# A change to a kernel

A Trainium2 kernel in raw Bass. Each change is traced through the code before it is run; then its result is given, and at the end why.

## The inputs

From the reference program:

~~~python
kernel_name = 'mk_recurrent_d1_jaxref_r8_b58ba0'
_drawn_inputs = setup_inputs
def setup_inputs(seed: int=0):
    np.random.seed(seed)
    _w = jnp.asarray
    def _L0_attn_setup():
        import jax, jax.numpy as jnp
        import numpy as np
        EMBED_DIM = 256
        NUM_HEADS = 32
        HEAD_DIM = EMBED_DIM // NUM_HEADS
        BATCH = 2
        SEQ_LEN = 256
        key = jax.random.key(seed)
        ks = jax.random.split(key, 5)
        scale = 1.0 / np.sqrt(EMBED_DIM)
        x = jax.random.normal(ks[0], (BATCH, SEQ_LEN, EMBED_DIM), dtype=jnp.float32)
        Wq = jax.random.normal(ks[1], (EMBED_DIM, EMBED_DIM), dtype=jnp.float32) * scale
        Wk = jax.random.normal(ks[2], (EMBED_DIM, EMBED_DIM), dtype=jnp.float32) * scale
        Wv = jax.random.normal(ks[3], (EMBED_DIM, EMBED_DIM), dtype=jnp.float32) * scale
        Wo = jax.random.normal(ks[4], (EMBED_DIM, EMBED_DIM), dtype=jnp.float32) * scale
        return {'x': x, 'Wq': Wq, 'Wk': Wk, 'Wv': Wv, 'Wo': Wo}
    _L0_attn_in = _L0_attn_setup()
    def _L0_ffn_setup():
        import jax, jax.numpy as jnp
        import numpy as np
        N_GROUP = 8
        TOPK_GROUP = 3
        TOP_K = 6
        ROUTED_SCALE = 1.0
        key = jax.random.key(seed)
        ks = jax.random.split(key, 8)
        B, S, H, I, E = (2, 256, 256, 128, 32)
        SI = 2 * I
        s = 0.02
        return {'hidden_states': jax.random.normal(ks[0], (B, S, H), jnp.float32), 'gate_weight': jax.random.normal(ks[1], (E, H), jnp.float32) * s, 'w1': jax.random.normal(ks[2], (E, I, H), jnp.float32) * s, 'w2': jax.random.normal(ks[3], (E, H, I), jnp.float32) * s, 'w3': jax.random.normal(ks[4], (E, I, H), jnp.float32) * s, 'sw1': jax.random.normal(ks[5], (SI, H), jnp.float32) * s, 'sw2': jax.random.normal(ks[6], (H, SI), jnp.float32) * s, 'sw3': jax.random.normal(ks[7], (SI, H), jnp.float32) * s}
    _L0_ffn_in = _L0_ffn_setup()
    _d = {'L0_attn_x': _L0_attn_in['x'], 'L0_attn_Wq': _L0_attn_in['Wq'], 'L0_attn_Wk': _L0_attn_in['Wk'], 'L0_attn_Wv': _L0_attn_in['Wv'], 'L0_attn_Wo': _L0_attn_in['Wo'], 'L0_ffn_gate_weight': _L0_ffn_in['gate_weight'], 'L0_ffn_w1': _L0_ffn_in['w1'], 'L0_ffn_w2': _L0_ffn_in['w2'], 'L0_ffn_w3': _L0_ffn_in['w3'], 'L0_ffn_sw1': _L0_ffn_in['sw1'], 'L0_ffn_sw2': _L0_ffn_in['sw2'], 'L0_ffn_sw3': _L0_ffn_in['sw3']}
    _x0 = _d['L0_attn_x']
    _d['L0_attn_x'] = jax.random.normal(jax.random.fold_in(jax.random.key(seed), 1), (8, 512, 256), dtype=_x0.dtype)
    del _x0
    return _d
def setup_inputs(seed=0):
    import zlib
    import numpy as np
    out = dict(_drawn_inputs(seed))
    spreads = {}
    factors = {'L0_attn_Wq': 7.196,
     'L0_attn_Wk': 7.267,
     'L0_attn_Wv': 7.167,
     'L0_attn_Wo': 7.189,
     'L0_ffn_gate_weight': 8.0,
     'L0_ffn_w1': 8.0,
     'L0_ffn_w2': 8.0,
     'L0_ffn_w3': 8.0,
     'L0_ffn_sw1': 7.606,
     'L0_ffn_sw2': 7.551,
     'L0_ffn_sw3': 7.53}
    for name, (base, spread) in spreads.items():
        noise = np.random.default_rng([zlib.crc32(name.encode()), seed]).standard_normal(out[name].shape)
        drawn = base * np.exp(spread * noise) if base else spread * noise
        out[name] = jnp.asarray(drawn.astype(out[name].dtype))
    for name, factor in factors.items():
        out[name] = (out[name] * factor).astype(out[name].dtype)
    return out
~~~

## The kernel

This version passes the check below. Parts that the changes do not touch are left out, as marked.

~~~python
from contextlib import ExitStack
import numpy as np
import concourse.bass as bass
from concourse import mybir
ALU = mybir.AluOpType
ACT = mybir.ActivationFunctionType
F32 = mybir.dt.float32
BF16 = mybir.dt.bfloat16
F16 = mybir.dt.float16
I32 = mybir.dt.int32
AX_X = mybir.AxisListType.X
P = 128
B, S, H = 8, 512, 256
T = B * S
TILES = T // P
TB = S // P
HC = H // P
E, I, SI = 32, 128, 256
GROUPS, TOP_GROUPS, TOP_K = 8, 3, 6
PER_GROUP = E // GROUPS
# ... lines 21 to 27 stand in the diff
ROW = H + EXTRA
C_WEIGHT, C_TOKEN, C_SLOT = H, H + E, H + E + 1
LAST_RING = 4
WEXP = HC * 2 * I + H
# ... lines 32 to 47 stand in the diff
    if not item.static:
        eng.sem_inc(waited, 1)
def rolled(eng, total, unroll, peel, body):
    for c in range(peel):
        body(Item(0, c, unroll))
# ... lines 53 to 71 stand in the diff
    loop_to = (total - most) // unroll * unroll
    for s in range(-most, loop_from):
        step(0, s)
# ... lines 75 to 81 stand in the diff
    with ExitStack() as ctx:
        def sb(name, shape, dt=F32):
            return ctx.enter_context(nc.sbuf_tensor(name, shape, dt))
        def sem(name):
            return ctx.enter_context(nc.semaphore(name))
# ... lines 87 to 90 left out
        acc_d = [nc.dram_tensor(f"acc{k}_d", [T + P, H], F32).ap() for k in range(ACCS)]
# ... lines 92 to 95 left out
        s_all = sb("s_all", [P, TILES * H])
# ... lines 97 to 102 left out
        def chunks(v, c=HC):
            return v.rearrange("p (c n) -> p c n", c=c)
        disp, xn, xnT = zip(*[(chunks(carve(TB * ROW), TB), chunks(carve(TB * H), TB), chunks(carve(HC * S)))
                              for _ in range(2)])
        raw_last = early[:, 0:EB * WEXP]
# ... lines 108 to 111 left out
        pad = sb("pad", [P, ROW])
        ident = sb("ident", [P, P])
        tri = sb("tri", [P, P], BF16)
        ones = sb("ones", [P, P], BF16)
        work = sb("work", [P, 9 * 512 + 2 * 1024])
        def part(at, n, c=None):
            return chunks(work[:, at:at + n], c) if c else work[:, at:at + n]
        g_s, a_s, p_s, r_s, m_s = (part(512 * k, 512, HC) for k in range(5))
        silu_s = [part(2560 + 512 * k, 512) for k in range(2)]
        hT_s = part(3584, 1024, HC)
# ... lines 122 to 132 stand in the diff
        gs, ggt, geq, gpref, gsel = (carve(gfull) for _ in range(5))
        expd = shifted
        cnt_et, inc_et, pos, wts = gt, eq, pref, scores
        sel16 = sb("sel16", [P, full], BF16)
        restart = sb("restart", [P, full])
        restart4 = sb("restart4", [P, full])
# ... lines 139 to 153 left out
        w_off, w_col, w_row = tables
# ... lines 155 to 157 left out
        def last(k):
            return w_all[:, k * TB * H:(k + 1) * TB * H]
        accs_l = [[last((ACCS + 2) * k + n) for k in range(LAST_RING)] for n in range(ACCS)]
        g_l, o_l = ([last((ACCS + 2) * k + ACCS + n) for k in range(LAST_RING)] for n in range(2))
        ps = ctx.enter_context(nc.psum_tensor("ps", [P, 8, 512], F32))
        s_waited_dve, s_waited_pool, s_waited_sp = (sem(f"s_waited_{e}") for e in ("dve", "pool", "sp"))
        s_const = sem("s_const")
# ... lines 165 to 170 stand in the diff
        s_stats = sem("s_stats")
        s_ln = sem("s_ln")
        s_var = sem("s_var")
        s_std = sem("s_std")
        s_xn = sem("s_xn")
# ... lines 176 to 183 left out
        s_sel = sem("s_sel")
        s_cnt = sem("s_cnt")
        s_pos = sem("s_pos")
# ... lines 187 to 192 left out
        s_g_ps, s_a_ps, s_s_ps, s_r_ps, s_m_ps = (sem(f"s_{n}_ps") for n in "gasrm")
        s_g, s_a, s_p, s_r, s_m = (sem(f"s_{n}") for n in "gaprm")
        s_ab_ps = sem("s_ab_ps")
        s_silu = sem("s_silu")
# ... lines 197 to 199 left out
        s_at_ps = sem("s_at_ps")
        s_at = sem("s_at")
# ... lines 202 to 206 left out
        s_zero = sem("s_zero")
        s_slot = sems("s_slot", SLOT_RING)
        s_eT_ps, s_eab_ps, s_ehT_ps, s_ey_ps = (sem(n) for n in ("s_eT_ps", "s_eab_ps", "s_ehT_ps", "s_ey_ps"))
        s_eThi, s_eT, s_esilu, s_eh = (sem(n) for n in ("s_eThi", "s_eT", "s_esilu", "s_eh"))
        s_ehThi, s_ehT, s_ey = (sem(n) for n in ("s_ehThi", "s_ehT", "s_ey"))
        s_add = sems("s_add", SLOT_RING)
        s_xl = sem("s_xl")
        s_fin = sems("s_fin", LAST_RING)
        s_sum, s_gate, s_sg, s_o = (sem(n) for n in ("s_sum", "s_gate", "s_sg", "s_o"))
        s_out = sems("s_out", LAST_RING)
        def weights_of(b, low):
            return w16[:, bass.ds(b.n * (EB * 2 * WEXP), EB * 2 * WEXP)].rearrange(
                "p (e c) -> p e c", e=EB)[:, :, low * WEXP:(low + 1) * WEXP]
        def raw_weights(b, last):
            v = raw_last if last else w_all[:, bass.ds((b.n + 1) * (EB * WEXP), EB * WEXP)]
            return v.rearrange("p (e c) -> p e c", e=EB)
        block = ctx.enter_context(nc.Block())
        ENG = mybir.EngineType
        @block.sync
        def _(sp):
            for b in range(B):
                sp.dma_start(s_all[:, b * TB * H:(b + 1) * TB * H].rearrange("p (t c) -> p t c", c=H),
                             x_b[b]).then_inc(s_x[b], 16)
            def rows(b):
                sp.wait_ge(s_xn, b.n * TB + TB)
                settle(sp, s_waited_sp, b)
                if b.behind(2):
                    sp.wait_ge(s_disp[b.slot], b.rounds(16 * TB * TOP_K))
                sp.dma_start(disp[b.slot][:, :, 0:H], xn[b.slot]).then_inc(s_rows[b.slot], 16)
# ... lines 236 to 242 stand in the diff
                    sp.dma_start(table_d[k].rearrange("(c p) -> p c", p=P), table[:, k, :]).then_inc(s_table_d, 16)
            sp.wait_ge(s_table_d, 48)
            for k in range(3):
                sp.dma_start(tables[k][:, 1:1 + 2 * P], table_d[k:k + 1, :]).then_inc(s_tables, 16)
            sp.wait_ge(s_tables, 48)
            for k in range(2):
                sp.wait_ge(s_disp[k], 16 * TOP_K * TILES // 2)
            sp.wait_ge(s_pads, 32)
            sp.wait_ge(s_at, 2 * B)
            for k in range(2):
                sp.wait_ge(s_acc0[k], 16 * (B // 2))
            def load_slots(t, row):
# ... lines 255 to 269 stand in the diff
                for dst, src in zip(accs_l, acc_b):
                    sp.dma_start(dst[b.slot].rearrange("p (t c) -> p t c", c=H), src[b.n]).then_inc(s_fin[b.slot], 16)
            def store_out(b):
                sp.wait_ge(s_o, b.n + 1)
                sp.dma_start(out_b[b.n], o_l[b.slot].rearrange("p (t c) -> p t c", c=H)).then_inc(s_out[b.slot], 16)
            for c in range(LAST_RING):
                load_last(Item(0, c, LAST_RING))
            for c in range(B - LAST_RING):
                sp.wait_ge(s_gate, c + 1)
# ... lines 279 to 282 left out
            for k in range(LAST_RING):
                sp.wait_ge(s_out[k], 16 * (B // LAST_RING))
        @block.gpsimd
        def _(pool):
            pool.memset(ident[:], 0.0).then_inc(s_const, 1)
            pool.memset(pad[:], 0.0).then_inc(s_const, 1)
            pool.memset(tri[:], 1.0).then_inc(s_const, 1)
            pool.memset(ones[:], 1.0).then_inc(s_const, 1)
            for k in range(2):
                pool.memset(disp[k][:, :, C_TOKEN:ROW], 0.0).then_inc(s_const, 1)
            for r in (restart, restart4, restart8):
                pool.memset(r[:], 1.0).then_inc(s_const, 1)
            pool.iota(token_i[:], pattern=[[P, TB]], base=0, channel_multiplier=1).then_inc(s_const, 1)
            pool.iota(tile_i[:], pattern=[[P, 2]], base=0, channel_multiplier=1).then_inc(s_const, 1)
            pool.iota(first_i[:], pattern=[[REGION, E]], base=P + 1, channel_multiplier=0).then_inc(s_const, 1)
            pool.wait_ge(s_const, 12)
            pool.affine_select(out=ident[:], in_=ident[:], compare_op=ALU.not_equal, fill=1.0,
                               base=0, pattern=[[-1, P]], channel_multiplier=1).then_inc(s_const, 1)
            pool.iota(pad[:, C_TOKEN:C_TOKEN + 1].bitcast(I32), pattern=[[0, 1]], base=T, channel_multiplier=1).then_inc(s_const, 1)
            pool.affine_select(out=tri[:], in_=tri[:], compare_op=ALU.is_gt, fill=0.0,
                               base=0, pattern=[[1, P]], channel_multiplier=-1).then_inc(s_const, 1)
            for r, n in ((restart, E), (restart4, TB), (restart8, GROUPS)):
                pool.memset(r[:].rearrange("p (t e) -> p t e", e=n)[:, :, 0:1], 0.0).then_inc(s_const, 1)
            def scatter_rows(b):
                pool.wait_ge(s_rows[b.slot], b.rounds(16) + 16)
                pool.wait_ge(s_extra, b.n + 1)
                settle(pool, s_waited_pool, b)
                for t in range(TB):
                    for k in range(TOP_K):
                        at = disp[b.slot][:, t, C_SLOT + k:C_SLOT + k + 1].bitcast(I32)
                        pool.indirect_dma_start(slots_d[:, :], bass.IndirectOffsetOnAxis(ap=at, axis=0),
                                                disp[b.slot][:, t, :], None, bounds_check=SLOTS - 1,
                                                oob_is_err=False).then_inc(s_disp[b.slot], 16)
            rolled(pool, B, 2, 0, scatter_rows)
            pool.wait_ge(s_zero, 16 * ACCS)
            def add_rows(t):
                if t.behind(ACCS):
                    pool.wait_ge(s_add[(t.slot - ACCS) % SLOT_RING], t.rounds(16, back=ACCS) + 16)
                pool.wait_ge(s_ey, t.n + 1)
# ... lines 322 to 328 stand in the diff
                pool.wait_ge(s_gate, b.n + 1)
                pool.tensor_tensor(g_l[b.slot], g_l[b.slot], s_all[:, bass.ds(b.n * (TB * H), TB * H)],
                                   ALU.mult).then_inc(s_sg, 1)
            rolled(pool, B, LAST_RING, 0, gate)
        @block.scalar
        def _(act):
# ... lines 335 to 338 left out
            def root(b):
                act.wait_ge(s_var, b.n + 1)
                act.activation(std[:], var[:], ACT.Sqrt).then_inc(s_std, 1)
            def turned(b):
                for n in range(2):
# ... lines 344 to 370 stand in the diff
                    act.wait_ge(s_y_ps, b.n * 2 + n + 1)
                    act.activation(y_s[b.slot][:, 2 * n:2 * n + 2, :],
                                   ps[:, 6 + n, :].rearrange("p (t c) -> p t c", c=H), ACT.Copy).then_inc(s_y, 1)
                act.wait_ge(s_r_ps, b.n + 1)
# ... lines 375 to 404 stand in the diff
                    act.wait_ge(s_eab_ps, t.n - 1)
                act.wait_ge(s_eT_ps, t.n + 1)
                act.activation(xT[t.slot % 2][:, 0], chunks(ps[:, t.slot % 2, 0:H]), ACT.Copy, scale=X_UP).then_inc(s_eThi, 1)
            def silu(t):
                if t.behind(2):
                    act.wait_ge(s_eh, t.n - 1)
                act.wait_ge(s_eab_ps, t.n + 1)
                act.activation(silu_e[t.slot % 2], ps[:, 2 + t.slot % 2, 0:I], ACT.Silu,
                               scale=1.0 / (X_UP * W_UP)).then_inc(s_esilu, 1)
            def turned_hidden(t):
                act.wait_ge(s_ehT_ps, t.n + 1)
                if t.behind(2):
                    act.wait_ge(s_ey_ps, t.n - 1)
# ... lines 418 to 427 stand in the diff
            def gate(b):
                act.wait_ge(s_sum, b.n * (ACCS - 1) + ACCS - 1)
                if b.behind(LAST_RING):
                    act.wait_ge(s_o, b.n - LAST_RING + 1)
                act.activation(g_l[b.slot], accs_l[0][b.slot], ACT.Silu).then_inc(s_gate, 1)
            rolled(act, B, LAST_RING, LAST_RING, gate)
        @block.tensor
        def _(pe):
            pe.wait_ge(s_const, 18)
            pe.wait_ge(s_gw, 16)
# ... lines 438 to 445 stand in the diff
                                              xn[b.slot][:, 2 * n + t, c * P:(c + 1) * P], ident[:])
                    mm.then_inc(s_xt_ps, 1)
                if b.behind(1):
                    pe.wait_ge(s_h, b.n * HC - 1)
                for t in range(TB):
                    if t % 2 == 0:
                        pe.wait_ge(s_xt, b.n * 2 + t // 2 + 1)
                    for c in range(HC):
# ... lines 454 to 459 stand in the diff
                        mm = pe.matmul(ps[:, bank, m * H:(m + 1) * H], lhs[:, k, m * P:(m + 1) * P], rhs[:, k, :],
                                       start=(k == 0), stop=(k == HC - 1))
                mm.then_inc(done, 1)
            def shared_up(b, m):
                for w in range(2):
                    for k in range(HC):
                        mm = pe.matmul(ps[:, 4 + 2 * m + w, :], sw13[:, w, k, m * P:(m + 1) * P], xnT[b.slot][:, k, :],
                                       start=(k == 0), stop=(k == HC - 1))
                mm.then_inc(s_ab_ps, 1)
            def by_tile(b, bank, lhs, rhs, done):
                for n in range(2):
                    for t in range(2):
                        for k in range(HC):
                            at = (2 * n + t) * P
# ... lines 474 to 476 left out
            def batch(b, more=True):
                xb = xn[b.slot]
                if b.behind(1):
                    pe.wait_ge(s_m, b.n)
                for m in range(HC):
                    for t in range(TB):
                        mm = pe.matmul(ps[:, 0, m * H:(m + 1) * H], xb[:, t, m * P:(m + 1) * P], xb[:, t, :],
# ... lines 484 to 525 stand in the diff
            pe.wait_ge(s_wlo, B)
            pe.wait_ge(s_at, 2 * B)
            pe.wait_ge(s_y, 2 * B)
            def turn_rows(t):
                pe.wait_ge(s_slot[t.slot], t.rounds(16) + 16)
# ... lines 531 to 546 left out
            def turn_hidden(t):
# ... lines 548 to 550 left out
                pe.transpose(ps[:, 4 + t.slot % 2, 0:P], h_e[t.slot % 2], ident[:]).then_inc(s_ehT_ps, 1)
# ... lines 552 to 563 left out
        def _(dve):
            LN_STEPS = 8
            LINKS = 36
            def normal(b, var_done=None):
                base = b.n * LN_STEPS
                xb = s_all[:, bass.ds(b.n * (TB * H), TB * H)]
                for t in range(TB):
                    dve.bn_stats(stats[:, t, :], s_all[:, bass.ds(b.n * (TB * H) + t * H, H)]).then_inc(s_stats, 1)
                dve.wait_ge(s_stats, b.n * TB + TB)
                settle(dve, s_waited_dve, b)
                for t in range(TB):
                    ins = dve.bn_aggr(mv[:, t, :], stats[:, t, :])
                ins.then_inc(s_ln, 1)
                dve.wait_ge(s_ln, base + 1)
                dve.tensor_scalar(var[:], mv[:, :, 1], EPS, None, ALU.add).then_inc(s_var, 1)
            def normal_end(b):
                base = b.n * LN_STEPS
                dve.wait_ge(s_std, b.n + 1)
                dve.reciprocal(rough[:], std[:]).then_inc(s_ln, 1)
                dve.wait_ge(s_ln, base + 2)
                dve.tensor_tensor(newt[:], rough[:], rough[:], ALU.mult).then_inc(s_ln, 1)
                dve.wait_ge(s_ln, base + 3)
                dve.tensor_tensor(newt[:], newt[:], var[:], ALU.mult).then_inc(s_ln, 1)
                dve.wait_ge(s_ln, base + 4)
                dve.tensor_scalar(newt[:], newt[:], -0.5, 1.5, ALU.mult, ALU.add).then_inc(s_ln, 1)
                dve.wait_ge(s_ln, base + 5)
                dve.tensor_tensor(rstd[:], rough[:], newt[:], ALU.mult).then_inc(s_ln, 3)
                dve.wait_ge(s_ln, base + LN_STEPS)
                if b.behind(2):
                    dve.wait_ge(s_rows[b.slot], b.rounds(16))
                    dve.wait_ge(s_g_ps, b.n - 1)
                for t in range(TB):
                    dve.tensor_scalar(xn[b.slot][:, t, :], s_all[:, bass.ds(b.n * (TB * H) + t * H, H)],
                                      mv[:, t, 0:1], rstd[:, t:t + 1], ALU.subtract, ALU.mult).then_inc(s_xn, 1)
            links = {"n": 0, "b": None}
            def then(ins):
                links["n"] += 1
                ins.then_inc(s_chain, 1)
                dve.wait_ge(s_chain, links["b"].n * LINKS + links["n"])
            def by(v, n):
                return v.rearrange("p (t e) -> p t e", e=n)
            def spread(v, n):
                return v.unsqueeze(2).to_broadcast([P, v.shape[1], n])
            def choose(vals, n, k, above, same, prefix, chosen, again):
                settle(dve, s_waited_dve, links["b"])
                for t in range(TB):
                    ins = dve.max(top8[:, t, :], vals[:, t * n:(t + 1) * n])
# ... lines 611 to 619 left out
            def route(b):
                links["n"], links["b"] = 0, b
                dve.wait_ge(s_lg, b.n + 1)
                then(dve.tensor_reduce(row1[:], by(logits, E), AX_X, ALU.max))
                dve.tensor_tensor(by(shifted, E), by(logits, E), spread(row1[:], E), ALU.subtract).then_inc(s_shift, 1)
                dve.wait_ge(s_exp, b.n + 1)
                then(dve.tensor_reduce(row2[:], by(expd, E), AX_X, ALU.add))
                then(dve.reciprocal(row3[:], row2[:]))
                then(dve.tensor_tensor(by(scores, E), by(expd, E), spread(row3[:], E), ALU.mult))
                then(dve.tensor_reduce(gs, scores.rearrange("p (n g) -> p n g", g=PER_GROUP), AX_X, ALU.max))
                choose(gs, GROUPS, TOP_GROUPS, ggt, geq, gpref, gsel, restart8[:])
                then(dve.tensor_tensor(masked.rearrange("p (n g) -> p n g", g=PER_GROUP),
                                       scores.rearrange("p (n g) -> p n g", g=PER_GROUP),
                                       gsel.unsqueeze(2).to_broadcast([P, gfull, PER_GROUP]), ALU.mult))
                choose(masked, E, TOP_K, gt, eq, pref, sel, restart[:])
                dve.tensor_copy(sel16[:], sel).then_inc(s_sel, 1)
# ... lines 636 to 647 stand in the diff
                then(dve.tensor_tensor(pos, pos, sel, ALU.mult))
                settle(dve, s_waited_dve, b)
                for t in range(TB):
                    ins = dve.max(top8[:, t, :], pos[:, t * E:(t + 1) * E])
                then(ins)
                if b.behind(2):
                    dve.wait_ge(s_disp[b.slot], b.rounds(16 * TB * TOP_K))
                d = disp[b.slot]
                dve.tensor_scalar(d[:, :, C_SLOT:C_SLOT + TOP_K].bitcast(I32), top8[:, :, 0:TOP_K], -1.0, None, ALU.add)
                dve.tensor_copy(d[:, :, C_TOKEN].bitcast(I32), token[:])
                then(dve.tensor_tensor(wts, masked, sel, ALU.mult))
                dve.tensor_scalar(token[:], token[:], float(S), None, ALU.add)
                then(dve.tensor_reduce(row1[:], by(wts, E), AX_X, ALU.add))
                then(dve.tensor_scalar(row2[:], row1[:], 1e-20, W_UP, ALU.add, ALU.mult))
                then(dve.reciprocal(row3[:], row2[:]))
                ins = dve.tensor_tensor(d[:, :, C_WEIGHT:C_WEIGHT + E], by(wts, E), spread(row3[:], E), ALU.mult)
                ins.then_inc(s_extra, 1)
                left = LINKS - links["n"]
                assert left > 0, links
                dve.tensor_copy(row2[:], row3[:]).then_inc(s_chain, left)
            def hidden(b, m):
                dve.wait_ge(s_silu, b.n * HC + m + 1)
                dve.tensor_tensor(hT_s[:, m, :], silu_s[m], ps[:, 5 + 2 * m, :], ALU.mult).then_inc(s_h, 1)
            def low_weights(b, last):
                dve.wait_ge(s_whi, b.n + 1)
# ... lines 673 to 685 stand in the diff
                dve.wait_ge(s_mx, b.n + 1)
                dve.tensor_scalar(nmx[:], mx[:], -SCALE, None, ALU.mult).then_inc(s_nmx, 1)
                dve.wait_ge(s_ex, b.n * HC + HC)
                dve.reciprocal(rinv[:], rsum[:]).then_inc(s_ri, 1)
# ... lines 690 to 706 stand in the diff
                then(dve.tensor_tensor(used[:], first[:], used[:], ALU.subtract))
                then(dve.tensor_scalar(padded_i[:], used[:], float(P - 1), None, ALU.add))
                then(dve.tensor_scalar(padded_i[:], padded_i[:], -P, None, ALU.bitwise_and))
                then(dve.tensor_copy(padded[:], padded_i[:]))
                then(dve.tensor_tensor_scan(ends[:], padded[:], padded[:], 0.0, ALU.add, ALU.bypass))
                then(dve.scalar_tensor_tensor(shift[:], first[:], -1.0, ends[:], ALU.add, ALU.subtract))
                then(dve.tensor_scalar(ends[:], ends[:], 1.0 / P, None, ALU.mult))
                dve.memset(jump[:, E - 1:E], float(SLOTS))
                then(dve.tensor_tensor(jump[:, 0:E - 1], shift[:, 1:E], shift[:, 0:E - 1], ALU.subtract))
                for c in range(2):
                    ins = dve.tensor_scalar(pairs[:, c, :], ends[:], tile_f[:, c:c + 1], None, ALU.is_le)
                then(ins)
                dve.tensor_reduce(expert[:], pairs[:], AX_X, ALU.add)
                then(dve.tensor_tensor(jumps[:], pairs[:], jump[:].unsqueeze(1).to_broadcast([P, 2, E]), ALU.mult))
                then(dve.tensor_reduce(begin[:], jumps[:], AX_X, ALU.add))
                then(dve.scalar_tensor_tensor(begin[:], tile_f[:], float(P), begin[:], ALU.mult, ALU.add))
                then(dve.tensor_scalar(begin[:], begin[:], shift[:, 0:1], None, ALU.add))
                then(dve.tensor_scalar(expert[:], expert[:], float(E - 1), None, ALU.min))
# ... lines 725 to 748 stand in the diff
                                         ALU.mult, ALU.subtract).then_inc(s_eT, 1)
            def hidden_rows(t):
                dve.wait_ge(s_esilu, t.n + 1)
                if t.behind(2):
                    dve.wait_ge(s_ehT_ps, t.n - 1)
                dve.scalar_tensor_tensor(h_e[t.slot % 2], ps[:, 2 + t.slot % 2, I:2 * I], 1.0 / (X_UP * W_UP),
                                         silu_e[t.slot % 2], ALU.mult, ALU.mult).then_inc(s_eh, 1)
# ... lines 756 to 761 left out
            def sum_y(b):
                dve.wait_ge(s_fin[b.slot], b.rounds(16 * ACCS) + 16 * ACCS)
                a = [v[b.slot] for v in accs_l]
                for k in range(1, ACCS):
                    dve.tensor_tensor(a[0], a[0], a[k], ALU.add).then_inc(s_sum, 1)
                    if k < ACCS - 1:
                        dve.wait_ge(s_sum, b.n * (ACCS - 1) + k)
            def finish(b):
                dve.wait_ge(s_sg, b.n + 1)
                if b.behind(LAST_RING):
                    dve.wait_ge(s_out[b.slot], b.rounds(16))
                dve.tensor_tensor(o_l[b.slot], g_l[b.slot], x_last[:, bass.ds(b.n * (TB * H), TB * H)], ALU.add).then_inc(s_o, 1)
# ... lines 774 to 804 left out
~~~

## The check

Each version is built for the chip and then run in the instruction-level simulator with its race detector on. The run must end, and the outputs must be finite and agree with the reference within bounds. A version can fail by a data race, a semaphore race, a deadlock, NaN or inf, wrong values, a read of memory that it has not written, or a refusal by the build. The simulator fills memory that was never written with NaN and refuses most reads of bytes that still belong to an earlier tile.

## Change 1, to the kernel above

~~~diff
--- before.py
+++ after.py
@@ -21,7 +21,6 @@
 HEAD_DIM = 8
 SCALE = 1.0 / float(np.sqrt(HEAD_DIM))
 EPS = 1e-5
-SLOT_TILES = T * TOP_K // P + E
 REGION = P + T
 SLOTS = E * REGION + P
 EXTRA = 48
@@ -32,16 +31,25 @@
 EB = E // B
 X_UP, W_UP = 256.0, 64.0
 PARTS = ((0, 0), (0, 1), (1, 0))
+SLOT_RING = 12
+OUT_RING = 6
+ACCS = 3
+SLOT_TILES = -(-(T * TOP_K // P + E) // SLOT_RING) * SLOT_RING
+LAST_RING = 4
+WEXP = HC * 2 * I + H
+EB = E // B
+X_UP, W_UP = 256.0, 64.0
+PARTS = ((0, 0), (0, 1), (1, 0))
 SLOT_RING = 8
 ACCS = 2
 class Item:
-    def __init__(self, base, c, unroll):
-        self.base, self.c, self.unroll = base, c, unroll
-        self.n = base + c
-        self.static = isinstance(base, int)
+    def __init__(self, round, c, unroll):
+        self.round, self.c, self.unroll = round, c, unroll
+        self.static = isinstance(round, int)
+        self.n = round * unroll + c
         self.slot = c % unroll
     def rounds(self, each, back=0):
-        return self.base * (each // self.unroll) + each * ((self.c - back) // self.unroll)
+        return self.round * each + each * ((self.c - back) // self.unroll)
     def behind(self, k):
         return not self.static or self.n >= k
 def settle(eng, waited, item):
@@ -53,19 +61,19 @@
     if peel < total:
         with eng.Fori(peel // unroll, total // unroll) as r:
             for c in range(unroll):
-                body(Item(r * unroll, c, unroll))
+                body(Item(r, c, unroll))
 def registers(nc, engine, table, at, n, most):
     return nc.values_load_multi_w_load_instructions(
         table[0:1, bass.ds(at + 1, n)], engines=[engine], min_val=0, max_val=most,
         skip_runtime_bounds_check_because="the tables' entries are bounded where they are computed")[1]
-def skewed(eng, total, stages, numbers=None, loop_from=2 * SLOT_RING, unroll=SLOT_RING):
+def skewed(eng, total, stages, numbers=None, loop_from=SLOT_RING, unroll=SLOT_RING):
     most = max(lead for _, lead in stages)
     least = min(lead for _, lead in stages)
-    def step(base, c, loaded=None):
+    def step(round, c, loaded=None):
         for stage, lead in stages:
-            if isinstance(base, int) and not 0 <= c + lead < total:
+            if isinstance(round, int) and not 0 <= c + lead < total:
                 continue
-            item = Item(base, c + lead, unroll)
+            item = Item(round, c + lead, unroll)
             if numbers:
                 item.number = loaded[c + lead - least] if loaded else lambda n=item.n: numbers(n, 1)[0]
             stage(item)
@@ -75,7 +83,7 @@
     with eng.Fori(loop_from // unroll, loop_to // unroll) as r:
         loaded = [lambda v=v: v for v in numbers(r * unroll + least, unroll + most - least)] if numbers else None
         for c in range(unroll):
-            step(r * unroll, c, loaded)
+            step(r, c, loaded)
     for s in range(loop_to, total - least):
         step(0, s)
 def gated_attention_moe(nc, x, wq, wk, wvT, wo, gwT, wexp, sw13T, sw2T, out):
@@ -122,11 +130,15 @@
         y_s = [part(4608 + 1024 * k, 1024, TB) for k in range(2)]
         mx, nmx, rsum, rinv = (sb(n, [P, HC]) for n in ("mx", "nmx", "rsum", "rinv"))
         slot = part(0, SLOT_RING * ROW, SLOT_RING)
-        xT = [part(2432 + 256 * k, 256).bitcast(F16).rearrange("p (s c n) -> p s c n", s=2, c=HC) for k in range(2)]
-        silu_e = [part(2944 + 128 * k, 128) for k in range(2)]
-        h_e = [part(3200 + 128 * k, 128) for k in range(2)]
-        hT_e = [chunks(part(3456 + 128 * k, 128).bitcast(F16), 2) for k in range(2)]
-        y_e = part(3712, SLOT_RING * H, SLOT_RING)
+        at = SLOT_RING * ROW
+        xT = [part(at + H * k, H).bitcast(F16).rearrange("p (s c n) -> p s c n", s=2, c=HC) for k in range(2)]
+        at += 2 * H
+        silu_e, h_e = ([part(at + (2 * n + k) * I, I) for k in range(2)] for n in range(2))
+        at += 4 * I
+        hT_e = [chunks(part(at + I * k, I).bitcast(F16), 2) for k in range(2)]
+        at += 2 * I
+        y_e = part(at, OUT_RING * H, OUT_RING)
+        assert at + OUT_RING * H <= work.shape[1]
         w16 = w_all[:].bitcast(F16)
         full, gfull = TB * E, TB * GROUPS
         logits, shifted, scores, masked, gt, eq, pref, sel = (carve(full) for _ in range(8))
@@ -165,6 +177,7 @@
         s_w = sem("s_w")
         s_gw = sem("s_gw")
         s_wexp = sem("s_wexp")
+        s_wlast = sem("s_wlast")
         s_whi = sem("s_whi")
         s_wlo = sem("s_wlo")
         s_x = sems("s_x", B)
@@ -236,7 +249,7 @@
             rolled(sp, B, 2, 2, rows)
             sp.wait_ge(s_disp[0], 16 * TOP_K * TILES // 2)
             sp.wait_ge(s_at, 2 * (B - 1))
-            sp.dma_start(raw_last, wexp[:, (B - 1) * EB * WEXP:]).then_inc(s_wexp, 16)
+            sp.dma_start(raw_last, wexp[:, (B - 1) * EB * WEXP:]).then_inc(s_wlast, 16)
             sp.wait_ge(s_table, 1)
             with nc.allow_non_contiguous_dma(reason="three small tables"):
                 for k in range(3):
@@ -255,15 +268,15 @@
                 if t.behind(SLOT_RING):
                     sp.wait_ge(s_add[t.slot], t.rounds(16))
                 sp.dma_start(slot[:, t.slot, :], slots_d[bass.ds(row, P), :]).then_inc(s_slot[t.slot], 16)
-            def round_of_slots(base):
-                for c, row in enumerate(registers(nc, ENG.SP, w_row, base, SLOT_RING, SLOTS - P)):
-                    load_slots(Item(base, c, SLOT_RING), row)
+            def round_of_slots(r):
+                for c, row in enumerate(registers(nc, ENG.SP, w_row, r * SLOT_RING, SLOT_RING, SLOTS - P)):
+                    load_slots(Item(r, c, SLOT_RING), row)
             round_of_slots(0)
             sp.wait_ge(s_wlo, B)
             sp.dma_start(x_last.rearrange("p (b t c) -> p b t c", t=TB, c=H),
                          x.rearrange("(b t p) c -> p b t c", t=TB, p=P)).then_inc(s_xl, 16)
             with sp.Fori(1, SLOT_TILES // SLOT_RING) as r:
-                round_of_slots(r * SLOT_RING)
+                round_of_slots(r)
             for k in range(SLOT_RING):
                 sp.wait_ge(s_add[k], 16 * (SLOT_TILES // SLOT_RING))
             def load_last(b):
@@ -322,7 +335,7 @@
                 settle(pool, s_waited_pool, t)
                 to = slot[:, t.slot, C_TOKEN:C_TOKEN + 1].bitcast(I32)
                 pool.indirect_dma_start(acc_d[t.slot % ACCS][:, :], bass.IndirectOffsetOnAxis(ap=to, axis=0),
-                                        y_e[:, t.slot, :], None, bounds_check=T + P - 1, oob_is_err=False,
+                                        y_e[:, t.slot % OUT_RING, :], None, bounds_check=T + P - 1, oob_is_err=False,
                                         compute_op=ALU.add).then_inc(s_add[t.slot], 16)
             rolled(pool, SLOT_TILES, SLOT_RING, SLOT_RING, add_rows)
             def gate(b):
@@ -344,27 +357,43 @@
                     act.wait_ge(s_xt_ps, b.n * 2 + n + 1)
                     act.activation(xnT[b.slot][:, :, 2 * n * P:(2 * n + 2) * P].rearrange("p c (t n) -> p t c n", t=2),
                                    ps[:, 2 + n, :].rearrange("p (t c n) -> p t c n", t=2, c=HC), ACT.Copy).then_inc(s_xt, 1)
+            def gate_scores(b):
                 act.wait_ge(s_lg_ps, b.n + 1)
                 if b.behind(1):
                     act.wait_ge(s_shift, b.n)
                 act.activation(logits, ps[:, 4, 0:full], ACT.Copy).then_inc(s_lg, 1)
-            def batch(b, last=False, normal=True):
                 act.wait_ge(s_shift, b.n + 1)
                 act.activation(expd, shifted, ACT.Exp).then_inc(s_exp, 1)
+            def high_weights(b, last):
+                if last:
+                    act.wait_ge(s_wlast, 16)
+                else:
+                    act.wait_ge(s_wexp, b.n * 16 + 16)
+                if b.behind(1):
+                    act.wait_ge(s_wlo, b.n)
+                act.activation(weights_of(b, 0), raw_weights(b, last), ACT.Copy, scale=W_UP).then_inc(s_whi, 1)
+            def batch(b, normal=True, last=False):
                 if not last:
                     act.dma_start(w_all[:, bass.ds((b.n + 1) * (EB * WEXP), EB * WEXP)],
                                   wexp[:, bass.ds(b.n * (EB * WEXP), EB * WEXP)]).then_inc(s_wexp, 16)
                 act.wait_ge(s_g_ps, b.n + 1)
                 act.activation(g_s, chunks(ps[:, 0, :]), ACT.Copy).then_inc(s_g, 1)
-                for m in range(HC):
-                    act.wait_ge(s_ab_ps, b.n * HC + m + 1)
-                    act.activation(silu_s[m], ps[:, 4 + 2 * m, :], ACT.Silu).then_inc(s_silu, 1)
+                act.wait_ge(s_ab_ps, b.n * HC + 1)
+                act.activation(silu_s[0], ps[:, 4, :], ACT.Silu).then_inc(s_silu, 1)
+                act.wait_ge(s_a_ps, b.n + 1)
+                act.activation(a_s, chunks(ps[:, 1, :]), ACT.Copy).then_inc(s_a, 1)
+                act.wait_ge(s_ab_ps, b.n * HC + 2)
+                act.activation(silu_s[1], ps[:, 6, :], ACT.Silu).then_inc(s_silu, 1)
                 if not last:
-                    turned(Item(b.base, b.c + 1, 2))
+                    turned(Item(b.round, b.c + 1, 2))
                 act.wait_ge(s_nmx, b.n + 1)
                 for c in range(HC):
                     act.activation(p_s[:, c, :], ps[:, 0, c * H:(c + 1) * H], ACT.Exp, bias=nmx[:, c:c + 1],
                                    scale=SCALE, accum_out=rsum[:, c:c + 1]).then_inc(s_ex, 1)
+                if last:
+                    high_weights(b, last)
+                else:
+                    gate_scores(Item(b.round, b.c + 1, 2))
                 for n in range(2):
                     if n == 0 and b.behind(2):
                         act.wait_ge(s_acc0[b.slot], b.rounds(16))
@@ -375,30 +404,37 @@
                 act.activation(r_s, chunks(ps[:, 1, :]), ACT.Copy).then_inc(s_r, 1)
                 act.wait_ge(s_y, b.n * 2 + 2)
                 act.dma_start(acc_b[0][b.n], y_s[b.slot]).then_inc(s_acc0[b.slot], 16)
+                act.wait_ge(s_m_ps, b.n + 1)
+                act.activation(m_s, chunks(ps[:, 0, :]), ACT.Copy).then_inc(s_m, 1)
+                for n in range(2):
+                    act.wait_ge(s_at_ps, b.n * 2 + n + 1)
+                    act.activation(s_all[:, bass.ds(b.n * (TB * H) + n * 2 * H, 2 * H)], ps[:, 2 + n, :], ACT.Copy).then_inc(s_at, 1)
                 if normal:
-                    root(Item(b.base, b.c + 2, 2))
-                act.wait_ge(s_wexp, b.n * 16 + 16)
-                if b.behind(1):
-                    act.wait_ge(s_wlo, b.n)
-                act.activation(weights_of(b, 0), raw_weights(b, last), ACT.Copy, scale=W_UP).then_inc(s_whi, 1)
+                    root(Item(b.round, b.c + 2, 2))
+                if not last:
+                    high_weights(b, last)
             root(Item(0, 0, 2))
+            turned(Item(0, 0, 2))
+            gate_scores(Item(0, 0, 2))
             root(Item(0, 1, 2))
-            turned(Item(0, 0, 2))
             act.wait_ge(s_const, 18)
             act.dma_start(acc_d[0][T:, :], pad[:, 0:H]).then_inc(s_zero, 16)
             act.dma_start(slots_d[E * REGION:, :], pad[:]).then_inc(s_pads, 16)
+            def zeros(a):
+                act.dma_start(a.rearrange("(t p) c -> p t c", p=P),
+                              pad[:, 0:H].unsqueeze(1).to_broadcast([P, TILES + 1, H])).then_inc(s_zero, 16)
             batch(Item(0, 0, 2))
             act.dma_start(slots_d[0:E * REGION, :].rearrange("(e r) c -> r e c", r=REGION)[0:P],
                           pad[:].unsqueeze(1).to_broadcast([P, E, ROW])).then_inc(s_pads, 16)
             batch(Item(0, 1, 2))
-            for a in acc_d[1:]:
-                act.dma_start(a.rearrange("(t p) c -> p t c", p=P),
-                              pad[:, 0:H].unsqueeze(1).to_broadcast([P, TILES + 1, H])).then_inc(s_zero, 16)
+            zeros(acc_d[1])
             with act.Fori(1, (B - 2) // 2) as r:
                 for c in range(2):
-                    batch(Item(r * 2, c, 2))
+                    batch(Item(r, c, 2))
+            for a in acc_d[2:]:
+                zeros(a)
             batch(Item(0, B - 2, 2), normal=False)
-            batch(Item(0, B - 1, 2), last=True, normal=False)
+            batch(Item(0, B - 1, 2), normal=False, last=True)
             act.wait_ge(s_tables, 48)
             def high_rows(t):
                 if t.behind(2):
@@ -418,10 +454,10 @@
                 act.activation(hT_e[t.slot % 2][:, 0], ps[:, 4 + t.slot % 2, 0:P], ACT.Copy).then_inc(s_ehThi, 1)
             def weigh(t):
                 column = t.number()
-                if t.behind(SLOT_RING):
-                    act.wait_ge(s_add[t.slot], t.rounds(16))
+                if t.behind(OUT_RING):
+                    act.wait_ge(s_add[(t.slot - OUT_RING) % SLOT_RING], t.rounds(16, back=OUT_RING) + 16)
                 act.wait_ge(s_ey_ps, t.n + 1)
-                act.activation(y_e[:, t.slot, :], ps[:, 6 + t.slot % 2, 0:H], ACT.Copy,
+                act.activation(y_e[:, t.slot % OUT_RING, :], ps[:, 6 + t.slot % 2, 0:H], ACT.Copy,
                                scale=slot[:, t.slot, bass.ds(column + C_WEIGHT, 1)]).then_inc(s_ey, 1)
             skewed(act, SLOT_TILES, [(high_rows, 2), (silu, 1), (turned_hidden, 0), (weigh, -1)],
                    lambda at, n: registers(nc, ENG.Activation, w_col, at, n, E - 1))
@@ -438,8 +474,8 @@
             def turn(b):
                 for n in range(2):
                     pe.wait_ge(s_xn, b.n * TB + 2 * n + 2)
-                    if n == 1 and b.behind(1):
-                        pe.wait_ge(s_pos, b.n)
+                    if n == 0 and b.behind(2):
+                        pe.wait_ge(s_at, b.n * 2 - 2)
                     for t in range(2):
                         for c in range(HC):
                             mm = pe.transpose(ps[:, 2 + n, (t * HC + c) * P:(t * HC + c + 1) * P],
@@ -454,6 +490,10 @@
                         mm = pe.matmul(ps[:, 4, t * E:(t + 1) * E], xnT[b.slot][:, c, t * P:(t + 1) * P],
                                        g_w[:, c, :], start=(c == 0), stop=(c == HC - 1))
                 mm.then_inc(s_lg_ps, 1)
+            def count(b):
+                pe.wait_ge(s_sel, b.n + 1)
+                pe.matmul(ps[:, 5, 0:full], ones[:], sel16[:], start=True, stop=True)
+                pe.matmul(ps[:, 5, full:2 * full], tri[:], sel16[:], start=True, stop=True).then_inc(s_cnt, 1)
             def product(bank, lhs, rhs, done):
                 for m in range(HC):
                     for k in range(HC):
@@ -484,42 +524,41 @@
                                        start=(t == 0), stop=(t == TB - 1))
                 mm.then_inc(s_g_ps, 1)
                 pe.wait_ge(s_lg, b.n + 1)
+                pe.wait_ge(s_pos, b.n + 1)
                 shared_up(b, 0)
                 pe.wait_ge(s_g, b.n + 1)
                 if b.behind(1):
                     pe.wait_ge(s_r, b.n)
                 product(1, g_s, w_k, s_a_ps)
-                pe.wait_ge(s_sel, b.n + 1)
-                if b.behind(1):
-                    pe.wait_ge(s_at, b.n * 2)
-                pe.matmul(ps[:, 3, 0:full], ones[:], sel16[:], start=True, stop=True)
-                pe.matmul(ps[:, 3, full:2 * full], tri[:], sel16[:], start=True, stop=True).then_inc(s_cnt, 1)
                 if b.behind(1):
                     pe.wait_ge(s_y, b.n * 2)
                 shared_up(b, 1)
                 pe.wait_ge(s_a, b.n + 1)
                 product(0, w_q, a_s, s_s_ps)
                 if more:
-                    turn(Item(b.base, b.c + 1, 2))
+                    turn(Item(b.round, b.c + 1, 2))
                 pe.wait_ge(s_h, b.n * HC + HC)
                 by_tile(b, 6, hT_s, sw2, s_y_ps)
                 pe.wait_ge(s_p, b.n * HC + HC)
                 product(1, p_s, w_o, s_r_ps)
                 pe.wait_ge(s_r, b.n + 1)
                 product(0, w_vT, r_s, s_m_ps)
+                if more:
+                    count(Item(b.round, b.c + 1, 2))
                 pe.wait_ge(s_m, b.n + 1)
                 if more:
                     pe.wait_ge(s_xt, b.n * 2 + 4)
                 else:
-                    pe.wait_ge(s_pos, b.n + 1)
+                    pe.wait_ge(s_at, b.n * 2)
                 by_tile(b, 2, xnT[b.slot], m_s, s_at_ps)
             turn(Item(0, 0, 2))
+            count(Item(0, 0, 2))
             pe.wait_ge(s_w, 16 * 6)
             batch(Item(0, 0, 2))
             batch(Item(0, 1, 2))
             with pe.Fori(1, (B - 2) // 2) as r:
                 for c in range(2):
-                    batch(Item(r * 2, c, 2))
+                    batch(Item(r, c, 2))
             batch(Item(0, B - 2, 2))
             batch(Item(0, B - 1, 2), more=False)
             pe.wait_ge(s_tables, 48)
@@ -636,12 +675,12 @@
             def place(b):
                 et = "p (e t) -> p e t"
                 dve.wait_ge(s_cnt, b.n + 1)
-                then(dve.tensor_copy(cnt_et.rearrange("p (e t) -> p t e", t=TB), by(ps[:, 3, 0:full], E)))
+                then(dve.tensor_copy(cnt_et.rearrange("p (e t) -> p t e", t=TB), by(ps[:, 5, 0:full], E)))
                 then(dve.tensor_tensor_scan(inc_et, restart4[:], cnt_et, 0.0, ALU.mult, ALU.add))
                 then(dve.tensor_tensor(cnt_et, inc_et, cnt_et, ALU.subtract))
                 then(dve.tensor_tensor(cnt_et.rearrange(et, t=TB), cnt_et.rearrange(et, t=TB), spread(first[:], TB), ALU.add))
                 dve.tensor_tensor(first[:], first[:], inc_et.rearrange(et, t=TB)[:, :, TB - 1], ALU.add)
-                ins = dve.tensor_tensor(by(pos, E), by(ps[:, 3, full:2 * full], E),
+                ins = dve.tensor_tensor(by(pos, E), by(ps[:, 5, full:2 * full], E),
                                         cnt_et.rearrange("p (e t) -> p t e", t=TB), ALU.add)
                 ins.then_inc(s_pos, 1)
                 dve.wait_ge(s_pos, b.n + 1)
@@ -673,13 +712,7 @@
                 dve.scalar_tensor_tensor(weights_of(b, 1), raw_weights(b, last), W_UP, weights_of(b, 0),
                                          ALU.mult, ALU.subtract).then_inc(s_wlo, 1)
             def batch(b, more=True, last=False):
-                route(b)
                 hidden(b, 0)
-                dve.wait_ge(s_a_ps, b.n + 1)
-                dve.tensor_copy(a_s, chunks(ps[:, 1, :])).then_inc(s_a, 1)
-                place(b)
-                if last:
-                    slot_tiles()
                 hidden(b, 1)
                 dve.wait_ge(s_s_ps, b.n + 1)
                 dve.tensor_reduce(mx[:], chunks(ps[:, 0, :]), AX_X, ALU.max).then_inc(s_mx, 1)
@@ -690,17 +723,15 @@
                 dve.wait_ge(s_ri, b.n + 1)
                 for c in range(HC):
                     dve.tensor_scalar(p_s[:, c, :], p_s[:, c, :], rinv[:, c:c + 1], None, ALU.mult).then_inc(s_p, 1)
+                if not last:
+                    route(Item(b.round, b.c + 1, 2))
+                    place(Item(b.round, b.c + 1, 2))
                 if more:
-                    normal(Item(b.base, b.c + 2, 2))
-                dve.wait_ge(s_m_ps, b.n + 1)
-                dve.tensor_copy(m_s, chunks(ps[:, 0, :])).then_inc(s_m, 1)
-                if more:
-                    normal_end(Item(b.base, b.c + 2, 2))
-                if not last:
-                    low_weights(b, False)
-                for n in range(2):
-                    dve.wait_ge(s_at_ps, b.n * 2 + n + 1)
-                    dve.tensor_copy(s_all[:, bass.ds(b.n * (TB * H) + n * 2 * H, 2 * H)], ps[:, 2 + n, :]).then_inc(s_at, 1)
+                    normal(Item(b.round, b.c + 2, 2))
+                    normal_end(Item(b.round, b.c + 2, 2))
+                elif not last:
+                    slot_tiles()
+                low_weights(b, last)
             def slot_tiles():
                 links["n"], links["b"] = 0, Item(0, B, 2)
                 then(dve.tensor_copy(used[:], first_i[:]))
@@ -725,24 +756,27 @@
                 dve.tensor_scalar(table[:, 0, :], expert[:], float(2 * WEXP), None, ALU.mult)
                 dve.tensor_copy(table[:, 1, :], expert[:])
                 dve.tensor_scalar(table[:, 2, :], begin[:], float(SLOTS - P), None, ALU.min).then_inc(s_table, 1)
-            for c in range(2):
-                dve.wait_ge(s_x[c], 16)
-                normal(Item(0, c, 2))
-                normal_end(Item(0, c, 2))
-            for c in range(2, B):
-                dve.wait_ge(s_x[c], 16)
+            dve.wait_ge(s_x[0], 16)
+            normal(Item(0, 0, 2))
+            normal_end(Item(0, 0, 2))
             dve.wait_ge(s_const, 18)
             dve.tensor_copy(tile_f[:], tile_i[:])
             dve.tensor_copy(token[:], token_i[:])
             dve.tensor_copy(first[:], first_i[:])
+            route(Item(0, 0, 2))
+            place(Item(0, 0, 2))
+            dve.wait_ge(s_x[1], 16)
+            normal(Item(0, 1, 2))
+            normal_end(Item(0, 1, 2))
+            for c in range(2, B):
+                dve.wait_ge(s_x[c], 16)
             batch(Item(0, 0, 2))
             batch(Item(0, 1, 2))
             with dve.Fori(1, (B - 2) // 2) as r:
                 for c in range(2):
-                    batch(Item(r * 2, c, 2))
+                    batch(Item(r, c, 2))
             batch(Item(0, B - 2, 2), more=False)
             batch(Item(0, B - 1, 2), more=False, last=True)
-            low_weights(Item(0, B - 1, 2), True)
             def low_rows(t):
                 dve.wait_ge(s_eThi, t.n + 1)
                 dve.scalar_tensor_tensor(xT[t.slot % 2][:, 1], chunks(ps[:, t.slot % 2, 0:H]), X_UP, xT[t.slot % 2][:, 0],
~~~

### Trace

**Step 1. The hunks, in order.**
- Constants: `SLOT_TILES` leaves its old place. A block with `SLOT_RING = 12`, `OUT_RING = 6`, `ACCS = 3`, a rounded `SLOT_TILES` and repeats of others is added above the context lines `SLOT_RING = 8`, `ACCS = 2`.
- `Item`: takes a round number; `n = round * unroll + c`; `rounds` multiplies `each` by the round.
- `rolled`/`skewed`: pass rounds; default `loop_from=SLOT_RING`.
- `work` parts: offsets computed; `y_e` has `OUT_RING` pieces.
- New `s_wlast` for `raw_last`.
- SP: rounds of slots by `r`.
- Pool: `add_rows` reads `y_e[:, t.slot % OUT_RING, :]`.
- ScalarE: `gate_scores`, `high_weights`, a_s, m_s and s_all copies move here; `zeros`; `weigh` uses `OUT_RING`.
- PE: `turn` waits on `s_at`; `count` into bank 5; `batch` reordered.
- DVE: `place` reads bank 5; `batch` routes b+1; prologue reordered.

**Step 2. Final constants.** Module lines run in order. `SLOT_TILES = -(-(T * TOP_K // P + E) // SLOT_RING) * SLOT_RING` runs with ring 12: 4096*6//128 + 32 = 224, and ceil(224/12) = 19, so it is 228. Then `SLOT_RING = 8` and `ACCS = 2` overwrite. Final values: ring 8, accumulators 2, out ring 6, tiles 228. 228 is not a multiple of 8, and 8 is not a multiple of 6. Both facts are followed below.

**Step 3. Item arithmetic.** With unroll 2, `rounds(16)` in round 1 slot 0 is 16, as before. For `back=6`, ring 8, static n=6: 16*((6-6)//8) = 0. Dynamic round r, c=0: 16r - 16. Lead -1 gives c=-1: slot 7, n = 8r-1. First dynamic n is 7, which is at least 6, so `behind` returning True is sound.

**Step 4. Space in `work`.** ROW is 304. 8*304 = 2432; xT to 2944; silu_e and h_e to 3456; hT_e to 3712; y_e to 3712+1536 = 5248. The size is 6656, so the assert holds.

**Step 5. Prologue: can it lock?** PE `turn(0)` ends in logits, ScalarE `gate_scores` copies them, DVE `route(0)` gives `s_shift`, ScalarE gives `s_exp`, DVE gives `s_sel`, PE `count(0)` gives `s_cnt`, and `place(0)` runs. Then `normal(1)` gives `s_var` 2, which ScalarE meets with `root(Item(0, 1, 2))` after `gate_scores`. The orders agree.

**Step 6. A batch, b=0.** PE: gram in bank 0, waits `s_lg` 1 and `s_pos` 1, `shared_up(0)`, product into bank 1. ScalarE: g, silu 0, a, silu 1. PE product to bank 0, then `turn(1)`. ScalarE `turned(1)` precedes `s_nmx`; PE gives `s_s_ps` before `turn`, so DVE proceeds. ScalarE `gate_scores(1)` waits `s_shift` 2; DVE reaches `route(1)` after `s_p`, whose inputs ScalarE has already given. PE `count(1)` waits `s_sel` 2 after issuing the products ScalarE needs. ScalarE's r, m and at copies come before `root(2)`, and DVE reaches `normal(2)` after `place(1)`. No cycle appears.

**Step 7. Are the moved PSUM banks free?** Bank 5: `count(b+1)` follows `pe.wait_ge(s_h, b.n * HC + HC)`, so `hidden(b,0)` has read it; the next `shared_up(b+1,0)` follows `s_pos` b+2, after DVE's reads. Bank 4: `turn(b+1)` waits `s_h` at 2(b+1)-1, which implies the silu read is done. Banks 2 and 3: `turn(b+1)` waits `s_at` 2b, both copies of batch b-1. Bank 0 for `s_m_ps`: `s_p` shows the exp is done. All ordered.

**Step 8. The last weights.** `raw_last` covers 4*768 = 3072 columns. If `early` starts with the slot 0 buffers, these are disp, xn and most of xnT of slot 0. SP waits `s_disp[0]` and `s_at` 14, which finishes batch 6. ScalarE in batch 7 waits `s_wlast` 16 and `s_wlo` 7; DVE gave the seventh in batch 6. The target columns held raw weights of batch 6, already consumed. Closed, apart from the left-out carving.

**Step 9. `y_e` with ring 6 over slots mod 8.** `weigh` writes and `add_rows` reads piece `t.slot % OUT_RING`. By t:
- t=0..5: pieces 0..5.
- t=6: slot 6, piece 0. t=7: slot 7, piece 1.
- t=8: slot 0, piece 0. t=9: slot 1, piece 1.

So t=8 overwrites the piece of t=6. What does it wait for? `act.wait_ge(s_add[(t.slot - OUT_RING) % SLOT_RING], t.rounds(16, back=OUT_RING) + 16)` with slot 0 gives s_add[2]; for static or dynamic n=8 the value is 16. That is the scatter of t=2, not t=6.

**Step 10. Does another chain order add 6 before weigh 8?** `s_ey_ps` 9 comes from PE. PE's earlier `turn_rows` needs SP's loads, and load t waits `s_add[t.slot]` of t-8. ScalarE at the step of weigh 8 has done `high_rows(11)`, so add 3 is complete. PE's leads are left out; ordering add 6 would need `turn_rows(14)` to have been required. Pool's chain makes add 6 wait for add 4, which delays add 6 and gives ScalarE nothing. `s_ey` goes from ScalarE to Pool only. So the indirect DMA of t=6, reading y_e piece 0, and ScalarE's write for t=8 have no order. The Trainium skill's DMA page says only the full semaphore count shows completion, with a fixed cost near 2 µs, so the overlap is real as well. It repeats for t=9 against t=7, and in each later round.

**Step 11. The count 228.** SP's `Fori(1, 228 // 8)` runs rounds 1..27, loading 224 tiles. Pool's `rolled` also covers 224. `skewed` covers all 228 tiles, so PE comes to t=224 and waits s_slot[0] for 28*16+16 = 464, with only 448 given. That hangs. It lies 216 tiles after the access of step 9.

**Step 12. Weighing.** Two faults stand: the unordered overwrite of `y_e` from t=8 on, and a wait never met at t=224. The race detector should meet the first one far earlier. The forecast is a data race on `y_e`; the hang is the second candidate, if the detector's report comes only after the run.

Verdict before the run: it fails with a data race (chance of passing: 2 in 100).

### Result

The version failed with a data race.

~~~text
RaceCondition: Single-core race (core 0)
WRITE(work) without proper synchronization with prior op READ(work) that updates s_add6 to 16, but this WRITE only waited on s_add6 >= 0. The prior op is SDMA packets on SWDGE queue 0 (qPoolDynamic) engines 0,1,2,3,4,5,6,7,8,9,10,11,12,13,14,15 (#198 on engine 0).
Prior Instruction I-523 :  PL DMACopy out=[dt.float32@acc0_d_set:[[256, 4224], [1, 256]]] in=[dt.float32@work_set+3712:[[6656, 128], [1, 256]], dt.int32@work_set+2112:[[6656, 128], [1, 1]], R[Pool_val_4223_521]] queue=qPoolDynamic mode=Copy oob_is_err=False cce_op=AluOpType.add single_packet=False ant_dge_precooked=False  update:S[s_add6]+=16
Current Instruction I-1250 : ACT Activation out=[dt.float32@work_set+3712:[[6656, 128], [1, 256]]] in=[dt.float32@ps_set+3072:[[4096, 128], [1, 256]], 0, dt.float32@work_set:R[Activation_tmp_1248][[6656, 128], [1, 1]], 0] func=ActivationFunctionType.Copy  update:S[s_ey]++1
~~~

## Trying a fix

Step 9 found this race: I-1250 is `weigh` writing `y_e` piece 0 (work column 3712), and I-523 is the t=6 scatter counted by `s_add6`. Step 2's trailing `SLOT_RING = 8` and `ACCS = 2` override 12 and 3; restoring those makes 6 divide the ring and also cures step 11.

~~~diff
--- before.py
+++ after.py
@@ -41,6 +41,4 @@
 X_UP, W_UP = 256.0, 64.0
 PARTS = ((0, 0), (0, 1), (1, 0))
-SLOT_RING = 8
-ACCS = 2
 class Item:
     def __init__(self, round, c, unroll):
~~~

With ring 12, tile t shares a piece with t-6, whose `s_add` count `weigh` awaits; 228 is 19 full rounds. `work` ends at 3648+512+512+256+1536 = 6464 of 6656, and 12 is a multiple of 3 accumulators. The last ring needs 20*1024 = 20480 columns; the split weights already span 24576. Left-out lines, register counts with longer rounds and the newly reached tail remain the risk; passing is likely. Chance of passing: 86 in 100.

The patched version passed the check.

The patch cures the overwrite: the passing run shows that the longer ring orders the `y_e` writes in the simulator, and it was not run on a chip. It gives up no part of the change, since 12 and 3 are what the added block sets. Only the ring's value touches the two faults: neither the wait in `weigh` nor the tile count uses `ACCS`. The hang of step 11 was never seen on its own. A ring of 8 with `OUT_RING = 4` would align the waits too, but then the tile count needs rounding to 8 as well.

## Why change 1 failed

The wait in `weigh` counts back `OUT_RING` tiles, while the piece follows the slot modulo `OUT_RING`. The two name the same earlier tile for every slot only if `SLOT_RING` is a multiple of `OUT_RING`. By the Trainium skill's DMA page, only the full semaphore increment shows a DMA complete. Before the change `y_e` had one piece per slot, guarded by `s_add[t.slot]`. On a chip the indirect DMA could add tile 8's rows to tile 6's tokens.

The trace in hindsight. The forecast was right. Step 9 decided it, on the constants found in step 2. Step 10 rested partly on the left-out PE leads; the message's `s_add6 >= 0` settles that no other chain orders the pair. Its claim that `s_ey` goes to Pool only is unsupported: PE rewrites the banks that `weigh` reads, and its waits for that are left out. The conclusion does not need the claim, since a PE wait on `s_ey` would carry ScalarE's progress and not the completion of the scatter. Step 8 rested on the left-out carving of `early`; the patched version keeps those lines and passed. The second fault, in step 11, recounts correctly, though PE's leads are left out there as well. The patched version does not have it: 228 is 19 rounds of 12.

To carry over. When a change gives a buffer a smaller ring than the semaphores that guard it, work out the final value of both constants, looking for later reassignments, and check that each wait counts the last tile that used the piece. Where the piece follows the slot modulo the smaller ring and the wait counts back by that ring, as here, the semaphore ring must be a multiple of it. Check also that all the loops cover the same tiles; here they do if the semaphore ring divides the trip count.
